# A change to a kernel

A Trainium2 kernel in Tile. Each change is traced through the code before it is run; then its result is given, and at the end why.

## The inputs

The reference program's inputs, by name, type and shape:

~~~text
x: float32 [4, 1024, 512]
cond_1024: float32 [4, 512]
mask_BxS_bf1: bool [4, 1024]
L0_cond_torus_dist: float32 [1, 1024, 1024]
L0_cond_ln1_g: float32 [512]
L0_cond_ln1_b: float32 [512]
L0_cond_Wqkv: float32 [512, 1536]
L0_cond_Wout: float32 [512, 512]
L0_cond_torus_scale: float32 [16]
L0_cond_ln2_g: float32 [512]
L0_cond_ln2_b: float32 [512]
L0_cond_W1: float32 [512, 2048]
L0_cond_b1: float32 [2048]
L0_cond_W2: float32 [2048, 512]
L0_cond_b2: float32 [512]
L0_cond_Wt: float32 [512, 1024]
L0_cond_bt: float32 [1024]
L1_cond_g1: float32 [512]
L1_cond_w_ada1: float32 [1024, 512]
L1_cond_b_ada1: float32 [1024]
L1_cond_w_qkv: float32 [1536, 512]
L1_cond_b_qkv: float32 [1536]
L1_cond_w_proj: float32 [512, 512]
L1_cond_b_proj: float32 [512]
L1_cond_g2: float32 [512]
L1_cond_w_ada2: float32 [1024, 512]
L1_cond_b_ada2: float32 [1024]
L1_cond_w_fc1: float32 [2048, 512]
L1_cond_b_fc1: float32 [2048]
L1_cond_w_fc2: float32 [512, 2048]
L1_cond_b_fc2: float32 [512]
~~~

## The kernel

This version passes the check below. Parts that the changes do not touch are left out, as marked.

~~~python
from collections import namedtuple
from contextlib import ExitStack
import concourse.bass as bass
import concourse.tile as tile
from concourse import mybir
from concourse._compat import with_exitstack
from concourse.masks import make_identity
F32 = mybir.dt.float32
BF16 = mybir.dt.bfloat16
U8 = mybir.dt.uint8
AF = mybir.ActivationFunctionType
ALU = mybir.AluOpType
AX = mybir.AxisListType
PSUM = bass.MemoryType.PSUM
DRAM = bass.MemoryType.DRAM
P = 128
B, L, D, H, F = 4, 1024, 512, 16, 2048
HD = D // H
KT = D // P
FT = F // P
FH = FT // 2
LT = L // P
NT = B * LT
NHG = D // P
HPG = H // NHG
QC = 256
NQ = QC // P
EPS = 1e-5
RMS_EPS = 1e-6
FMAX = 3.0e38
BIG = 1e30
MAGIC = 12582912.0
SCALE = float(HD) ** -0.5
ALL = {
    mybir.EngineType.PE, mybir.EngineType.DVE, mybir.EngineType.Activation, mybir.EngineType.Pool
}
Order = namedtuple("Order", "evict exps block back even odd")
ORDER_L0 = Order(("AAAA", "AAAD"), ((1, 2), (1, 2)), 2, (1, 2), (1, 2, 3, 5, 6, 7), (3, 6))
ORDER_L1 = Order(("AADA", "AAAD"), ((1, 2), (2, 2)), 0, (0, 2), (2, 6, 7), (2, 3, 6, 7))
@with_exitstack
def two_blocks(ctx: ExitStack, tc: tile.TileContext, a: dict, out: bass.AP):
    nc = tc.nc
    const = ctx.enter_context(tc.tile_pool(name="const", bufs=1))
    dram = ctx.enter_context(tc.tile_pool(name="dram", bufs=1, space=DRAM))
    def row(pool, name, parts=P, tag=None):
        v = a[name]
        t = pool.tile([parts, v.shape[0]], F32, name=f"row_{name}", tag=tag or f"row_{name}")
        nc.scalar.dma_start(t, v.partition_broadcast(parts))
        return t
    ident = const.tile([P, P], F32, name="ident")
    make_identity(nc, ident)
    identb = const.tile([P, P], BF16, name="identb")
    nc.vector.tensor_copy(identb, ident)
    ones = const.tile([P, P], F32, name="ones")
    nc.gpsimd.memset(ones, 1.0)
    onesb = const.tile([P, P], BF16, name="onesb")
    nc.gpsimd.memset(onesb, 1.0)
    eps_ln = const.tile([P, 1], F32, name="eps_ln")
    nc.gpsimd.memset(eps_ln, EPS)
    eps_rms = const.tile([P, 1], F32, name="eps_rms")
    nc.gpsimd.memset(eps_rms, RMS_EPS)
    vectors = {
        "L0_cond_bt": 2 * KT, "L0_cond_ln1_g": KT, "L0_cond_ln1_b": KT, "L0_cond_ln2_g": KT,
        "L0_cond_ln2_b": KT, "L0_cond_b1": FT,
    }
    nv = sum(vectors.values())
    vrows = const.tile([nv, P], F32, name="vrows")
    vcols = const.tile([P, nv], F32, name="vcols")
    tscale = const.tile([P, H], F32, name="tscale")
    columns, at = [], 0
    for n in vectors.values():
        columns.append(vcols[:, at : at + n])
        at += n
    btc, g1c, b1c, g2c, b2c, bf1c = columns
    def load_vectors():
        at = 0
        for name, n in vectors.items():
            nc.scalar.dma_start(vrows[at : at + n, :], a[name].rearrange("(t p) -> t p", p=P))
            at += n
        nc.scalar.dma_start(tscale, a["L0_cond_torus_scale"].partition_broadcast(P))
    mod_a = const.tile([P, KT, B], F32, name="mod_a")
    mod_b = const.tile([P, KT, B], F32, name="mod_b")
    ada_rows = {
        n: [dram.tile([2, D], F32, name=f"ada{n}_{b}") for b in range(B)] for n in (1, 2)
    }
    squares = const.tile([P, NT], F32, name="squares")
    wf1 = dram.tile([P, KT, F], BF16, name="wf1_q")
    wf2 = dram.tile([P, FT, D], BF16, name="wf2_q")
    w1s = dram.tile([P, FH, 7, 2, P], F32, name="w1s")
    w2s = dram.tile([P, 4, FH, D // 2], F32, name="w2s")
    x1, x2, x3 = (
        [dram.tile([P, D], F32, name=f"x{n}_{t}") for t in range(NT)] for n in (1, 2, 3)
    )
    def copy(i, o, x):
        if i % 2:
            nc.vector.tensor_copy(o, x)
        else:
            nc.scalar.copy(o, x)
    def norm_stats(small, xs):
        n = len(xs)
        mv = small.tile([P, n, 2], F32, name="mv")
        for i, x in enumerate(xs):
            st = small.tile([P, 6], F32, name="bnst")
            nc.vector.bn_stats(st, x)
            nc.vector.bn_aggr(mv[:, i, :], st)
        rstd = small.tile([P, n], F32, name="rstd")
        nc.scalar.activation(rstd, mv[:, :, 1], AF.Sqrt, bias=eps_ln)
        nc.vector.reciprocal(rstd, rstd)
        return mv, rstd
    def quantise(small, src, dst, wmean, deq, engine=nc.vector):
        am = small.tile([src.shape[0], 1], F32, name="am")
        nc.vector.tensor_reduce(am, src, AX.X, ALU.max, apply_absolute_value=True)
        s = factors(small, am, wmean, deq)
        engine.tensor_scalar(src, src, s, MAGIC, ALU.mult, ALU.add)
        nc.gpsimd.tensor_scalar(dst, src, 1.0, -MAGIC, ALU.mult, ALU.add)
    def factors(small, am, wmean, deq):
        n = am.shape[0]
        nc.vector.tensor_scalar(am, am, EPS, 1.0 / 127.0, ALU.max, ALU.mult)
        s = small.tile([n, 1], F32, name="qs")
        nc.vector.reciprocal(s, am)
        nc.vector.tensor_scalar_mul(deq, am, wmean[:n])
        return s
    def ternary(stage, small, psum, mean, src, dst):
        shape = list(src[0].shape)
        size = shape[1] * shape[2]
        def load(view):
            w = stage.tile([P, 2 * D], F32, name="wpiece", tag="wpiece")[:, :size]
            nc.sync.dma_start(w.rearrange("p (m n) -> p m n", m=shape[1]), view)
            return w
        part = small.tile([P, len(src)], F32, name="part", tag="part")
        w = load(src[0])
        for t in range(len(src)):
            yield
            after = load(src[t + 1]) if t + 1 < len(src) else None
            nc.vector.tensor_reduce(
                part[:, t : t + 1], w, AX.X, ALU.add, apply_absolute_value=True
            )
            w = after
        yield
        tot = psum.tile([P, len(src)], F32, name="tot", tag="mm")
        nc.tensor.matmul(tot, lhsT=ones, rhs=part, start=True, stop=True)
        nc.vector.tensor_reduce(mean, tot, AX.X, ALU.add)
        nc.vector.tensor_scalar(mean, mean, 1.0 / (len(src) * P * size), EPS, ALU.mult, ALU.max)
        s = small.tile([P, 1], F32, name="ws", tag="ws")
        nc.vector.reciprocal(s, mean)
        w = load(src[0])
        for t in range(len(src)):
            yield
            after = load(src[t + 1]) if t + 1 < len(src) else None
            nc.vector.tensor_scalar(w, w, s, 1.0, ALU.mult, ALU.min)
            nc.vector.tensor_scalar(w, w, -1.0, MAGIC, ALU.max, ALU.add)
            if isinstance(dst[t], tuple):
                q = stage.tile([P, 2 * D], BF16, name="wpiece_q", bufs=1)[:, :size]
# ... lines 154 to 161 left out
    def attention(pools, parts, softmax, clean, masked, pieces, early, guarded, order, aside, last):
        small, pts, ots, op, ps_s, ps_mm, ps_acc = pools
        begin, half, exp = softmax
        stats, prep, qkv, project = parts
        heads, sums, pt, es, lows, o_tiles, mask, accs = {}, {}, {}, {}, {}, {}, {}, {}
        def start(u, j):
            es[u, j] = begin(u[0], u[1], u[2] * NQ + u[3], j)
        def scores(u, c):
            b, hg, qc, qi = u
            qt = qc * NQ + qi
            if c == 0:
                if qi == 0:
                    sums[b, hg, qc] = small.tile([P, NQ, HPG], F32, name="sums")
                lows[u] = small.tile([P, HPG, 2], F32, name="low")
            qT, kT, _ = heads[b, hg]
            s = [ps_s.tile([P, 512], F32, name="scores", tag="s") for _ in range(HPG)]
            for j in range(HPG):
                rows = slice(j * HD, (j + 1) * HD)
                nc.tensor.matmul(
                    s[j], lhsT=qT[rows, bass.ts(qt, P)], rhs=kT[rows, bass.ts(c, 512)],
                    start=True, stop=mask[b] is None,
                )
            if mask[b] is not None:
                for j in range(HPG):
                    row1 = slice(j * HD, j * HD + 1)
                    nc.tensor.matmul(
                        s[j], lhsT=onesb[row1, :], rhs=mask[b][row1, bass.ts(c, 512)],
                        start=False, stop=True,
                    )
            for j in range(HPG):
                half(es[u, j], lows[u][:, j, :], c, s[j])
        def weigh(u, j):
            exp(es[u, j], lows[u][:, j, 1:2], sums[u[:3]][:, u[3], j : j + 1])
        def turn(u, j, h2, engine):
            b, hg, qc, qi = u
            if qi == 0:
                pt[b, hg, qc, j, h2] = pts.tile([P, LT // 2, QC], F32, name="pt", tag=f"pt{h2}")
            tr = ps_mm.tile([P, LT // 2, P], F32, name="tr", tag="mm")
            for k in range(LT // 2):
                nc.tensor.transpose(
                    tr[:, k, :], es[u, j][:, bass.ts(h2 * (LT // 2) + k, P)], ident
                )
            engine(pt[b, hg, qc, j, h2][:, :, bass.ts(qi, P)], tr)
        def product(pair, k):
            b, hg, qc = pair
            if k == 0:
                accs[pair] = ps_acc.tile([P, 2, QC], F32, name="acc", tag="acc")
            acc, v = accs[pair][:, 0, :], heads[b, hg][2]
            for j in range(HPG):
                nc.tensor.matmul(
                    acc[j * HD : (j + 1) * HD, :],
                    lhsT=v[:, k, j * HD : (j + 1) * HD],
                    rhs=pt[b, hg, qc, j, k // (LT // 2)][:, k % (LT // 2), :],
                    start=(k == 0), stop=(k == LT - 1),
                )
        def take(pair):
            o_t = ots.tile([P, QC], F32, name="o_t")
            clean(o_t, accs[pair][:, 0, :])
            r = sums.pop(pair)
            nc.vector.reciprocal(r, r)
            if guarded:
                nc.vector.tensor_scalar_max(r, r, 0.0)
            return pair, o_t, r
        def back(pair, o_t, r):
# ... lines 226 to 229 left out
            for q in range(NQ):
                if hg == 0:
                    o_tiles[b, qc * NQ + q] = op.tile([P, D], F32, name="o")
                nc.vector.tensor_tensor(
# ... lines 234 to 236 left out
                    tr[:, q, :].rearrange("p (j d) -> p j d", j=HPG),
                    r[:, q, :].unsqueeze(2).to_broadcast([P, HPG, HD]),
                    ALU.mult,
                )
# ... lines 241 to 249 left out
        SL = 8
        n_stats, n_prep, n_qkv, n_proj, n_begun, late = pieces
        plan = {}
        def spread(gen, n, first, last):
            slots = [
                s for s in range(first, last)
                if s % SL in (order.odd if s // SL % 2 else order.even)
            ]
            for p in range(n):
                plan.setdefault(slots[p * len(slots) // n], []).append((gen, 1))
            plan.setdefault(last - 1, []).append((gen, 1000))
        def in_turn(*gens):
            gens = list(gens)
            while gens:
                gen = gens.pop(0)
                for free in gen:
                    yield free
                    if free:
                        gens.append(gen)
                        break
# ... lines 270 to 292 left out
        for gen, n in ((stats(0), 1000), (begun, n_begun), (prep(0), 1000)):
            for _ in range(n):
                if next(gen, None) is None:
                    break
        for s, n in enumerate(late):
            plan.setdefault(s, []).insert(0, (begun, n))
        mask[0] = masked(0)
        for j in range(HPG):
            start(units[0], j)
        ready = None
        with tc.manual_schedule(engines=ALL):
            for i in range(end + (3 if last else nu)):
                now = units[i] if i < end else None
                old = units[i - 1] if 0 < i <= end else None
                pair = units[i - 3][:3] if i % 2 and 3 <= i < end + 3 else None
                for c in range(2):
                    if now:
# ... lines 310 to 318 left out
                    for k in range(4):
# ... lines 320 to 326 left out
                        for exp_of, at in zip(exps, order.exps[c]):
                            if at == k:
                                weigh(*exp_of)
                        if ready and (c, k) == order.back and not pair:
                            back(*ready)
                            ready = None
                        for gen, n in plan.get(SL * i + 4 * c + k, ()):
                            for _ in range(n):
                                if next(gen, None) is None:
                                    break
                    if i + 1 < end:
                        after = units[i + 1]
                        if c == 0 and after[0] not in mask:
                            mask[after[0]] = masked(after[0])
                        for j in (0, 1) if c == 0 else (2, 3):
                            start(after, j)
        return o_tiles
    def exponentials(e, low, total):
        nc.scalar.activation(e, e, AF.Exp, bias=low, scale=-1.0, accum_out=total)
    def turned_input(hT, b, k, c, xs, psum):
        tr = psum.tile([P, 4, P], F32, name="tr_x", tag="mm")
        for i in range(4):
            nc.tensor.transpose(tr[:, i, :], xs[i][:, bass.ts(k, P)], ident)
        nc.scalar.activation(
            hT[:, k, bass.ts(c, 512)], tr.rearrange("p t q -> p (t q)"), AF.Identity,
            scale=mod_a[:, k, b : b + 1], bias=mod_b[:, k, b : b + 1],
        )
    with ExitStack() as st:
        wp = st.enter_context(tc.tile_pool(name="l0w", bufs=1))
        wqkv = wp.tile([P, KT, 3 * D], F32, name="wqkv")
        wout = wp.tile([P, KT, D], F32, name="wout")
        xp = st.enter_context(tc.tile_pool(name="l0x", bufs=5))
        def load_x(b, t):
            x = xp.tile([P, D], F32, name="x_in")
            nc.sync.dma_start(x, a["x"][b, bass.ts(t, P), :])
            return x
        tmp = st.enter_context(tc.tile_pool(name="l0t", bufs=2))
        hp = st.enter_context(tc.tile_pool(name="l0h", bufs=1))
        qkvp = st.enter_context(tc.tile_pool(name="l0qkv", bufs=2))
        dp = st.enter_context(tc.tile_pool(name="l0d", bufs=2))
        sp = st.enter_context(tc.tile_pool(name="l0s", bufs=9))
        small = st.enter_context(tc.tile_pool(name="l0small", bufs=4))
        ps_s = st.enter_context(tc.tile_pool(name="l0ps_s", bufs=4, space=PSUM))
        ps_mm = st.enter_context(tc.tile_pool(name="l0ps_mm", bufs=3, space=PSUM))
        ps_acc = st.enter_context(tc.tile_pool(name="l0ps_acc", bufs=1, space=PSUM))
        with tc.tile_pool(name="mod", bufs=1) as ap, tc.manual_schedule(engines=ALL):
            TQ = 2 * D // 4
            gT = ap.tile([P, KT, 32], F32, name="gT")
            nc.gpsimd.memset(gT, 0.0)
            c0 = ap.tile([P, KT, B], F32, name="c0")
            x0 = ap.tile([P, 4, D], F32, name="x0")
            xs = [x0[:, t, :] for t in range(4)]
            wt = ap.tile([P, KT, 2 * D], F32, name="wt")
            def load_wt(queue, c):
                queue.dma_start(
                    wt[:, bass.ts(c, 2), :],
                    a["L0_cond_Wt"].rearrange("(t p) n -> p t n", p=P)[:, bass.ts(c, 2), :],
                )
            nc.sync.dma_start(c0, a["condT"].rearrange("(t p) b -> p t b", p=P))
            nc.sync.dma_start(
                x0, a["x"][0].rearrange("(t p) d -> p t d", p=P)[:, :4, :]
            )
            load_wt(nc.scalar, 0)
            load_wt(nc.sync, 1)
            load_vectors()
            xs += [load_x(0, t) for t in range(4, LT)]
            wq = a["L0_cond_Wqkv"].rearrange("(t p) (m n) -> p t m n", p=P, m=3)
            wq_sb = wqkv.rearrange("p t (m n) -> p t m n", m=3)
            for m in range(3):
                nc.sync.dma_start(wq_sb[:, :, m, :P], wq[:, :, m, :P])
            m0 = tmp.tile([P, L], U8, name="m8", bufs=1)
            nc.sync.dma_start(m0, a["mask"][0].partition_broadcast(P))
            dist0 = dp.tile([P, L], F32, name="dist")
            nc.sync.dma_start(dist0, a["L0_cond_torus_dist"][0, :P, :])
            for m in range(3):
                nc.sync.dma_start(wq_sb[:, :, m, P:], wq[:, :, m, P:])
            nc.sync.dma_start(wout, a["L0_cond_Wout"].rearrange("(t p) n -> p t n", p=P))
            nc.scalar.activation(gT[:, :, :B], c0, AF.Gelu_apprx_tanh)
            mv = ap.tile([P, LT, 2], F32, name="mv0")
            rstd = ap.tile([P, LT], F32, name="rstd0")
            def measure(t):
                bn = small.tile([P, 6], F32, name="bnst")
                nc.vector.bn_stats(bn, xs[t])
                nc.vector.bn_aggr(mv[:, t, :], bn)
            def normed(ts):
                at = slice(ts[0], ts[-1] + 1)
                nc.scalar.activation(rstd[:, at], mv[:, at, 1], AF.Sqrt, bias=eps_ln)
                nc.vector.reciprocal(rstd[:, at], rstd[:, at])
                for t in ts:
                    nc.vector.tensor_scalar(
                        xs[t], xs[t], mv[:, t, 0:1], rstd[:, t : t + 1],
                        ALU.subtract, ALU.mult,
                    )
            def rows_normed(c):
                for t in range(4 * c, 4 * c + 4):
                    measure(t)
                normed(range(4 * c, 4 * c + 4))
            rows_normed(0)
            v_ps = ps_mm.tile([P, nv], F32, name="v_ps", tag="mm")
            nc.tensor.transpose(v_ps, vrows, ident[:nv, :nv])
            nc.vector.tensor_copy(vcols, v_ps)
            tp4 = ps_mm.tile([P, TQ], F32, name="tp4", tag="mm")
            for k in range(KT):
                for j in range(4):
                    nc.tensor.matmul(
                        tp4[bass.ts(j, 32), :], lhsT=gT[:, k, :],
                        rhs=wt[:, k, bass.ts(j, TQ)], start=(k == 0), stop=(k == KT - 1),
                    )
            tpr = ap.tile([P, TQ], F32, name="tpr")
            nc.vector.tensor_copy(tpr, tp4)
            tp_ps = ps_mm.tile([P, TQ // P, 4, 32], F32, name="tp_ps", tag="mm")
            for n in range(TQ // P):
                nc.tensor.transpose(
                    tp_ps[:, n].rearrange("p j b -> p (j b)"), tpr[:, bass.ts(n, P)], ident
                )
            tp = ap.tile([P, 2 * KT, B], F32, name="tp")
            nc.vector.tensor_tensor(
                tp.rearrange("p (j n) b -> p j n b", j=4),
                tp_ps.rearrange("p n j b -> p j n b")[:, :, :, :B],
                btc.rearrange("p (j n) -> p j n", j=4).unsqueeze(3).to_broadcast(
                    [P, 4, TQ // P, B]
                ),
                ALU.add,
            )
            for o, v in ((mod_a, g1c), (mod_b, b1c)):
                nc.vector.scalar_tensor_tensor(
                    o, tp[:, :KT, :], 1.0, v.unsqueeze(2).to_broadcast([P, KT, B]),
                    ALU.add, ALU.mult,
                )
            nc.vector.tensor_tensor(mod_b, mod_b, tp[:, KT:, :], ALU.add)
            hT0 = hp.tile([P, KT, L], F32, name="hT")
            for k in range(KT):
                turned_input(hT0, 0, k, 0, xs[:4], ps_mm)
            rows_normed(1)
        pts = st.enter_context(tc.tile_pool(name="l0pt", bufs=6))
        op = st.enter_context(tc.tile_pool(name="l0o", bufs=LT))
        hT, rows, xs0 = {0: hT0}, {}, xs[4:]
        def masked(b):
            if b == 0:
                m8 = m0
            else:
                m8 = tmp.tile([P, L], U8, name="m8", bufs=1)
                nc.sync.dma_start(m8, a["mask"][b].partition_broadcast(P))
            m = tmp.tile([P, L], BF16, name="maskb")
            nc.gpsimd.tensor_scalar(m, m8, -BIG, BIG, ALU.mult, ALU.add)
            return m
        def stats(b):
            if b == 0:
                return
            mv = small.tile([P, LT, 2], F32, name="mv")
            for t in range(LT):
                st = small.tile([P, 6], F32, name="bnst")
                nc.vector.bn_stats(st, load_x(b, t))
                nc.vector.bn_aggr(mv[:, t, :], st)
                yield True
            rstd = small.tile([P, LT], F32, name="rstd")
            nc.scalar.activation(rstd, mv[:, :, 1], AF.Sqrt, bias=eps_ln)
            nc.vector.reciprocal(rstd, rstd)
            rows[b] = mv, rstd
            yield True
        def prep(b):
            if b == 0:
                for k in range(KT):
                    turned_input(hT[b], b, k, 1, xs0, ps_mm)
                    yield True
                return
            mv, rstd = rows.pop(b)
            hT[b] = hp.tile([P, KT, L], F32, name="hT")
            xs = []
            for t in range(LT):
                x = load_x(b, t)
                nc.vector.tensor_scalar(
                    x, x, mv[:, t, 0:1], rstd[:, t : t + 1], ALU.subtract, ALU.mult
                )
                xs.append(x)
                yield True
                if t % 4 < 3:
                    continue
                yield True
                yield True
                for k in range(KT):
                    turned_input(hT[b], b, k, t // 4, xs, ps_mm)
                    yield True
                xs = []
        def qkv(b, hg, heads):
            qT = qkvp.tile([P, L], F32, name="qT")
            kT = qkvp.tile([P, L], F32, name="kT")
            v = qkvp.tile([P, LT, P], F32, name="v")
            heads[b, hg] = qT, kT, v
            for half in range(2):
                for n, o in ((0, qT), (1, kT)):
                    mm = ps_mm.tile([P, 512], F32, name="qk_ps", tag="mm")
                    for k in range(KT):
                        nc.tensor.matmul(
                            mm,
                            lhsT=wqkv[:, k, bass.ds(n * D + hg * P, P)],
                            rhs=hT[b][:, k, bass.ts(half, 512)],
                            start=(k == 0),
                            stop=(k == KT - 1),
                        )
                        if k < KT - 1:
                            yield False
                    if n == 0:
                        nc.scalar.mul(o[:, bass.ts(half, 512)], mm, -SCALE)
                    else:
                        nc.vector.tensor_copy(o[:, bass.ts(half, 512)], mm)
                    yield True
                mm = ps_mm.tile([P, 4, P], F32, name="v_ps", tag="mm")
                for i in range(4):
                    for k in range(KT):
                        nc.tensor.matmul(
                            mm[:, i, :],
                            lhsT=hT[b][:, k, bass.ts(half * 4 + i, P)],
                            rhs=wqkv[:, k, bass.ds(2 * D + hg * P, P)],
                            start=(k == 0),
                            stop=(k == KT - 1),
                        )
                    if i < 3:
                        yield False
                nc.scalar.copy(v[:, half * 4 : half * 4 + 4, :], mm)
                yield True
        dists, ahead = {}, [dist0]
        def begin(b, hg, qt, j):
            if j == 0:
                if ahead:
                    dists[qt] = ahead.pop()
                else:
                    dists[qt] = dp.tile([P, L], F32, name="dist")
                    nc.sync.dma_start(dists[qt], a["L0_cond_torus_dist"][0, bass.ts(qt, P), :])
            h = hg * HPG + j
            e = sp.tile([P, L], F32, name="e")
            nc.gpsimd.tensor_scalar(
                e, dists[qt], tscale[:, h : h + 1], 1.0, ALU.mult, ALU.mult
            )
            return e
        def half_l0(e, low, c, s):
            e = e[:, bass.ts(c, 512)]
            nc.vector.tensor_tensor_reduce(
                out=e, in0=s, in1=e, op0=ALU.add, op1=ALU.min, scale=1.0,
                scalar=low[:, 0:1] if c else 3.0e38, accum_out=low[:, c : c + 1],
            )
        def clean(o, x):
            nc.vector.tensor_scalar(o, x, -FMAX, FMAX, ALU.max, ALU.min)
        def project(b, o_tiles):
            def turned(t):
                o = o_tiles.pop((b, t))
                tr = ps_mm.tile([P, KT, P], F32, name="tr_ot", tag="mm")
                for k in range(KT):
                    nc.tensor.transpose(tr[:, k, :], o[:, bass.ts(k, P)], ident)
                oT = tmp.tile([P, KT, P], F32, name="oT")
                copy(t, oT, tr)
                return oT
            oT = turned(0)
            yield True
            for t in range(LT):
                x = load_x(b, t)
                after = turned(t + 1) if t + 1 < LT else None
                yield True
                mm = ps_mm.tile([P, D], F32, name="out_ps", tag="mm")
                for k in range(KT):
# ... lines 587 to 590 left out
                    if k == 1:
                        yield False
                nc.vector.tensor_tensor(x, mm, x, ALU.add)
                nc.sync.dma_start(x1[b * LT + t], x)
                oT = after
                yield True
        def sums():
            sub, add = ALU.subtract, ALU.add
            w1 = a["L0_cond_W1"].rearrange("(c k p) (f n) -> p c k f n", c=2, p=P, f=2)
            w2 = a["L0_cond_W2"].rearrange("(f t p) (d n) -> p f t d n", f=2, p=P, d=2)
            def quarters(views):
                q = tmp.tile([P, 4, P], F32, name="quarters", bufs=1)
                for at, view in views:
                    nc.sync.dma_start(q[:, at, :], view)
                return q
            def combine(q, steps):
                for o, x, y, op in steps:
                    nc.gpsimd.tensor_tensor(q[:, o, :], q[:, x, :], q[:, y, :], op)
            for f in range(FH):
                for k in range(2):
# ... lines 611 to 613 left out
                    ])
                    yield True
                    nc.sync.dma_start(w1s[:, f, :2, k, :], q[:, 0:4:3, :])
                    nc.sync.dma_start(w1s[:, f, 6, k, :], q[:, 2, :])
                    yield True
                    combine(q, ((2, 1, 2, add), (1, 0, 1, sub), (0, 2, 0, sub), (3, 3, 0, sub)))
                    nc.sync.dma_start(w1s[:, f, 2:6, k, :], q)
                    yield True
            for f in range(FH):
                for n in range(2):
# ... lines 624 to 626 left out
                    ])
                    yield True
                    combine(q, ((0, 1, 0, sub), (1, 3, 1, sub), (3, 3, 0, sub), (2, 2, 3, sub)))
                    nc.sync.dma_start(w2s[:, :, f, bass.ts(n, P)], q)
                    yield True
        attention(
            (small, pts, tmp, op, ps_s, ps_mm, ps_acc), (stats, prep, qkv, project),
            (begin, half_l0, exponentials), clean, masked,
            (LT + 1, LT + 2 * KT + 4, 24, 1 + 3 * LT, 12, [2] * 6), early=False, guarded=True,
            order=ORDER_L0, aside=(sums(), 10 * FH), last=None,
        )
    w1p = ctx.enter_context(tc.tile_pool(name="l1w", bufs=1))
    wq1 = w1p.tile([P, KT, NHG, 3 * P], BF16, name="wq1")
    wp1 = w1p.tile([P, KT, D], BF16, name="wp1")
    bq = row(w1p, "b_qkv")
    mv2 = w1p.tile([P, NT, 2], F32, name="mv2")
    rms2 = w1p.tile([P, NT], F32, name="rms2")
    means = {n: w1p.tile([P, 1], F32, name=f"mean_{n}") for n in ("q", "p", "a1", "a2", 1, 2)}
    xqT, deqs = {}, {}
    def modulate(pool, tag, x, rstd, rows):
        xn = pool.tile([P, D], F32, name="xn", tag=tag)
        nc.vector.scalar_tensor_tensor(xn, x, rstd, rows[:, 0, :], ALU.mult, ALU.mult)
        nc.gpsimd.tensor_tensor(xn, xn, rows[:, 1, :], ALU.add)
        return xn
    def ada_load(pool, n, b, tag="ada"):
        t = pool.tile([P, 2, D], F32, name="ada", tag=tag)
        for i in range(2):
            nc.sync.dma_start(t[:, i, :], ada_rows[n][b][i].partition_broadcast(P))
        return t
    def row_scale(b, n):
        at = slice(b * LT, (b + n) * LT)
        mean, r = mv2[:, at, 0], rms2[:, at]
        nc.vector.tensor_tensor(r, mean, mean, ALU.mult)
        nc.vector.tensor_tensor(r, r, mv2[:, at, 1], ALU.add)
        nc.scalar.activation(r, r, AF.Sqrt, bias=eps_rms)
        nc.vector.reciprocal(r, r)
    def turn_bf16(psum, q, dst, tag="mm"):
        tr = psum.tile([P, KT, P], BF16, name="tr_q", tag=tag)
        for k in range(KT):
            nc.tensor.transpose(tr[:, k, :], q[:, bass.ts(k, P)], identb)
        nc.scalar.copy(dst, tr)
    def quantised_input(n, b, source, scale, pools, engine):
        adap, xp, xn_place, tmp, small, psum, home = pools
        rows = ada_load(adap, n, b)
        xqT[n, b] = home.tile([P, KT, L], BF16, name="xqT")
        deqs[n, b] = w1p.tile([P, LT], F32, name="deqs", bufs=2)
        xns, xqs = {}, {}
        for t in range(LT + 4):
            if t < LT:
                at = b * LT + t
                x = xp.tile([P, D], F32, name="xr")
                nc.sync.dma_start(x, source[at])
                xns[t] = modulate(*xn_place, x, scale[:, at : at + 1], rows)
            if 0 <= t - 2 < LT:
                xqs[t - 2] = tmp.tile([P, D], BF16, name="xq")
# ... lines 682 to 685 left out
            if 0 <= t - 4 < LT:
                turn_bf16(psum, xqs.pop(t - 4), xqT[n, b][:, :, bass.ts(t - 4, P)])
            yield True
    TB = 4
    TC = TB * P // 2
    with ExitStack() as st:
        hidp = st.enter_context(tc.tile_pool(name="f0hid", bufs=FH))
        w1ring = st.enter_context(tc.tile_pool(name="f0w1", bufs=2))
        w2ring = st.enter_context(tc.tile_pool(name="f0w2", bufs=6))
        wp = st.enter_context(tc.tile_pool(name="f0w", bufs=1))
        hp = st.enter_context(tc.tile_pool(name="f0h", bufs=1))
        cp = st.enter_context(tc.tile_pool(name="f0c", bufs=2))
        xp = st.enter_context(tc.tile_pool(name="f0x", bufs=TB))
        xin = st.enter_context(tc.tile_pool(name="f0xin", bufs=2))
        tmp = st.enter_context(tc.tile_pool(name="f0t", bufs=3))
        stage = st.enter_context(tc.tile_pool(name="f0st", bufs=3))
        adap = st.enter_context(tc.tile_pool(name="f0ada", bufs=1))
        small = st.enter_context(tc.tile_pool(name="f0small", bufs=2))
        ps_mm = st.enter_context(tc.tile_pool(name="f0ps", bufs=2, space=PSUM))
        ps_p = st.enter_context(tc.tile_pool(name="f0ps_p", bufs=2, space=PSUM))
        b2r = row(wp, "L0_cond_b2")
        def groups(name, m):
            view = a[name].rearrange("(t p) n -> p t n", p=P)
            return [view[:, bass.ts(t, m), :] for t in range(view.shape[1] // m)]
        def modulation(n, cqT, c_deq):
            wb = adap.tile([P, KT, 2 * D], BF16, name="wada")
# ... lines 712 to 716 left out
            deq = adap.tile([B, 1], F32, name="deq_a")
            nc.vector.tensor_tensor(deq, c_deq, means[f"a{n}"][:B], ALU.mult)
            for half in range(2):
                bias = adap.tile([B, D], F32, name="bias")
# ... lines 721 to 724 left out
                emb = adap.tile([B, D], F32, name="emb", tag="cond")
                yield
                yield
                e_ps = ps_mm.tile([B, D], F32, name="e_ps", tag="mm")
# ... lines 729 to 738 left out
        def beside():
            yield from ternary(
                stage, small, ps_mm, means["q"],
                [g[:, :, bass.ts(h, 6 * P)] for g in groups("w_qkv", 1) for h in range(2)],
                [
                    wq1[:, k, bass.ts(h, 2), :].rearrange("p g n -> p (g n)").unsqueeze(1)
                    for k in range(KT) for h in range(2)
                ],
            )
            c = adap.tile([B, D], F32, name="cond", tag="cond")
            nc.sync.dma_start(c, a["cond_1024"])
            one = adap.tile([P, 1], F32, name="one")
            nc.gpsimd.memset(one, 1.0)
            yield
            cq = adap.tile([B, D], BF16, name="cq")
            c_deq = adap.tile([B, 1], F32, name="c_deq")
            quantise(small, c, cq, one, c_deq)
            yield
            cqT_ps = ps_mm.tile([P, KT, B], BF16, name="cqT_ps", tag="mm")
            for k in range(KT):
                nc.tensor.transpose(cqT_ps[:, k, :], cq[:, bass.ts(k, P)], identb[:B, :B])
            cqT = adap.tile([P, KT, B], BF16, name="cqT")
# ... lines 761 to 767 left out
            yield from ternary(
                stage, small, ps_mm, means[1],
                [g[:, :, bass.ts(h, 2 * D)] for g in groups("w_fc1", 1) for h in range(2)],
                [(wf1[:, k : k + 1, bass.ts(h, 2 * D)], None) for k in range(KT) for h in range(2)],
            )
            yield from ternary(
                stage, small, ps_mm, means[2], groups("w_fc2", 2),
                [(wf2[:, bass.ts(t, 2), :], None) for t in range(FH)],
            )
            yield
# ... lines 778 to 782 left out
        def load(blk):
            xs = [xp.tile([P, 2, D], F32, name="xr") for _ in range(2)]
            for i in range(TB):
                nc.sync.dma_start(xs[i // 2][:, i % 2], x1[blk * TB + i])
            return xs
        def norm(xs):
            mv, rstd = norm_stats(small, [xs[i // 2][:, i % 2] for i in range(TB)])
            xh = []
            for i in range(TB):
                x = tmp.tile([P, D], F32, name="xh", bufs=4)
# ... lines 793 to 801 left out
        def turn(xh, hT, k):
            tr = ps_mm.tile([P, TB, P], F32, name="tr", tag="mm")
            for i in range(TB):
                nc.tensor.transpose(tr[:, i, :], xh[i][:, bass.ts(k, P)], ident)
            nc.vector.tensor_scalar(
                hT[k // 2][:, k % 2].rearrange("p h q -> p (h q)"),
                tr.rearrange("p t q -> p (t q)"),
                g2c[:, k : k + 1], b2c[:, k : k + 1], ALU.mult, ALU.add,
            )
        def input_tiles():
            return [hp.tile([P, 2, 2, TC], F32, name=f"hT{n}") for n in range(2)]
        def input_sums(hT):
            b11, b12, b21, b22 = (hT[i][:, :, j, :] for i in range(2) for j in range(2))
            t2, t3, t4 = (hp.tile([P, 2, TC], F32, name=f"t{n}") for n in (2, 3, 4))
            sub = ALU.subtract
            nc.vector.tensor_tensor(t3, b22, b12, sub)
            nc.vector.tensor_tensor(b12, b12, b11, sub)
            nc.vector.tensor_tensor(t2, b22, b12, sub)
            nc.vector.tensor_tensor(t4, b21, t2, sub)
            return {1: b11, 2: b21, 3: b22, 4: t4, 5: b12, 6: t2, 7: t3}
        w2v = a["L0_cond_W2"].rearrange("(f t p) n -> p f t n", f=2, p=P)
        def load_w1(f):
            w = {}
            for at, numbers in ((0, (1, 2)), (2, (6, 7, 5)), (5, (3, 4))):
                n = len(numbers)
                t = w1ring.tile([P, n, 2, P], F32, name=f"w1_{at}")
                nc.sync.dma_start(t, w1s[:, f, at : at + n])
                w |= {number: t[:, i] for i, number in enumerate(numbers)}
            return w
        def load_w2(n, h):
            w = w2ring.tile([P, 2, TC], F32, name="w2q")
            if n in (1, 2, 3):
                i, j = {1: (0, 0), 2: (1, 0), 3: (1, 1)}[n]
                view = w2v[:, i, bass.ts(h, 2), bass.ts(j, TC)]
            else:
                view = w2s[:, {5: 0, 7: 1, 4: 2, 6: 3}[n], bass.ts(h, 2), :]
            nc.sync.dma_start(w, view)
            return w
        def bank(n):
            return ps_p.tile([P, 2, TC], F32, name=f"p{n}", bufs=1 + (n in "yz"))
        def part(name, bufs=2):
            return cp.tile([P, 2, TC], F32, name=name, bufs=bufs)
        def both(x):
            return x.unsqueeze(1).to_broadcast([P, 2, TC])
        order = 1, 2, 6, 7, 5, 3, 4
        w1s_ahead, w2s_ahead = [], []
        def ahead_w1(f):
            w1s_ahead.append(load_w1(f))
        def ahead_w2(at, h):
            if at < len(order):
                w2s_ahead.extend(load_w2(order[at], q) for q in (2 * h, 2 * h + 1))
        def first(f, moving, more):
# ... lines 854 to 859 left out
            def product(n, o):
                for k in range(2):
                    nc.tensor.matmul(
                        o, lhsT=w[n][:, k, :], rhs=moving[n][:, k, :], start=k == 0, stop=k == 1
                    )
            def gelu(x, half, o):
                at = f + half * FH
                nc.scalar.activation(o, x, AF.Gelu_apprx_tanh, bias=bf1c[:, at : at + 1])
                return o
            h = {n: hidp.tile([P, TC], F32, name=f"a{n}") for n in range(1, 8)}
# ... lines 870 to 894 left out
        def block(xs, moving, steps, more):
            done = 0
            def step():
                nonlocal done
                for do in steps.get(done, ()):
                    do()
                done += 1
                if done % 2:
                    next(work, None)
            hid = []
            for f in range(FH):
                hid.append(first(f, moving, more or f + 1 < FH))
                next(work, None)
            def second(n, name):
                w = [w2s_ahead.pop(0) for _ in range(FH // 2)]
                p = bank(name)
                for t in range(2):
                    ahead_w2(order.index(n) + 1, t)
                    for f in range(FH):
                        nc.tensor.matmul(
                            p[:, t], lhsT=hid[f][n][:, bass.ts(t, P)], rhs=w[f // 2][:, f % 2],
                            start=f == 0, stop=f == FH - 1,
                        )
                    step()
                return p
# ... lines 920 to 944 left out
        def finish(blk, xs):
            for i in range(TB):
                nc.sync.dma_start(x2[blk * TB + i], xs[i // 2][:, i % 2])
        def measure(blk, xs):
            for i in range(TB):
                bn = small.tile([P, 6], F32, name="bnst")
                nc.vector.bn_stats(bn, xs[i // 2][:, i % 2])
                nc.vector.bn_aggr(mv2[:, blk * TB + i, :], bn)
        nblk = NT // TB
        now, after = {}, {}
# ... lines 955 to 961 left out
        ahead_w1(0)
        with tc.manual_schedule(engines=ALL):
            done = None
            for blk in range(nblk):
                steps = {}
                if done:
                    steps[0] = [lambda d=done: measure(*d)]
                if blk + 1 < nblk:
                    def rows(blk=blk):
                        after["x"] = load(blk + 1)
                    def normed():
                        after["h"] = norm(after["x"])
                    def turned(k):
                        if k == 0:
                            after["hT"] = input_tiles()
                        turn(after["h"], after["hT"], k)
                    def summed():
                        after["t"] = input_sums(after["hT"])
                    steps[2], steps[5], steps[12] = [rows], [normed], [summed]
                    for k in range(KT):
                        steps[8 + k] = [lambda k=k: turned(k)]
                block(now["x"], now["t"], steps, blk + 1 < nblk)
                finish(blk, now["x"])
                done = blk, now["x"]
                now = dict(after)
            measure(*done)
            for _ in work:
                pass
    st = ctx.enter_context(ExitStack())
    cp = st.enter_context(tc.tile_pool(name="a1c", bufs=1))
    sp = st.enter_context(tc.tile_pool(name="a1s", bufs=9))
    op = st.enter_context(tc.tile_pool(name="a1o", bufs=LT))
    tmp = st.enter_context(tc.tile_pool(name="a1t", bufs=3))
    xp = st.enter_context(tc.tile_pool(name="a1x", bufs=5))
    small = st.enter_context(tc.tile_pool(name="a1small", bufs=4))
    bp = row(cp, "L1_cond_b_proj")
    rms3 = cp.tile([P, NT], F32, name="rms3")
    banks = {}
    def row_scale3(b, n):
        at = slice(b * LT, (b + n) * LT)
        nc.scalar.activation(rms3[:, at], squares[:, at], AF.Sqrt, bias=eps_rms, scale=1.0 / D)
        nc.vector.reciprocal(rms3[:, at], rms3[:, at])
    def load_x2(b, t):
        x = xp.tile([P, D], F32, name="xr")
        nc.sync.dma_start(x, x2[b * LT + t])
        return x
    def project(b, o_tiles):
        oqs, oqTs, deq, xs = {}, {}, {}, {}
        for t in range(LT + 4):
            if t < LT:
                oqs[t] = tmp.tile([P, D], BF16, name="xq")
                deq[t] = small.tile([P, 1], F32, name="deq")
# ... lines 1014 to 1016 left out
            if 0 <= t - 1 < LT:
                oqTs[t - 1] = tmp.tile([P, KT, P], BF16, name="oqT")
# ... lines 1019 to 1021 left out
            if 0 <= t - 3 < LT:
                psum, tag = banks["out"]
                mm = psum.tile([P, D], F32, name="out_ps", tag=tag)
# ... lines 1025 to 1033 left out
            if 0 <= t - 4:
                at = b * LT + t - 4
                sq = tmp.tile([P, D], BF16, name="sq", bufs=1)
                nc.scalar.activation(
                    sq, xs.pop(t - 4), AF.Square, accum_out=squares[:, at : at + 1]
                )
            yield True
    with ExitStack() as inner:
        hp = inner.enter_context(tc.tile_pool(name="a1h", bufs=1))
        adap = inner.enter_context(tc.tile_pool(name="a1ada", bufs=1))
        pts = inner.enter_context(tc.tile_pool(name="a1pt", bufs=6))
        qkvp = inner.enter_context(tc.tile_pool(name="a1qkv", bufs=2))
        utmp = inner.enter_context(tc.tile_pool(name="a1u", bufs=3))
        ps_s = inner.enter_context(tc.tile_pool(name="a1ps_s", bufs=4, space=PSUM))
        ps_mm = inner.enter_context(tc.tile_pool(name="a1ps_mm", bufs=3, space=PSUM))
        ps_acc = inner.enter_context(tc.tile_pool(name="a1ps_acc", bufs=1, space=PSUM))
        banks["turned"] = banks["out"] = ps_mm, "mm"
        row_scale(1, B - 1)
        def first_of_ffn():
            row_scale3(0, B - 1)
            pools = adap, xp, (utmp, "xn"), utmp, small, ps_mm, w1p
            yield from quantised_input(2, 0, x3, rms3, pools, nc.gpsimd)
        def stats(b):
            return iter(())
        def prep(b):
            home = hp if b % 2 else w1p
            pools = adap, xp, (utmp, "xn"), utmp, small, ps_mm, home
            return quantised_input(1, b, x2, rms2, pools, nc.gpsimd) if b else iter(())
        def qkv(b, hg, heads):
            qkT = qkvp.tile([P, 2, L], F32, name="qkT")
            v = qkvp.tile([P, LT, P], F32, name="v")
# ... lines 1065 to 1067 left out
            for pair in range(LT // 2 + 1):
                if pair < LT // 2:
                    qk = qks[pair] = utmp.tile([P, 2, 3 * P], F32, name="qk", bufs=2)
                    for i in range(2):
                        t = pair * 2 + i
                        mm = ps_mm.tile([P, 3 * P], F32, name="qkv_ps", tag="mm")
# ... lines 1074 to 1082 left out
                        nc.gpsimd.tensor_copy(v[:, t, :], qk[:, i, 2 * P :])
                        yield True
                if pair == 0:
                    continue
                qk = qks.pop(pair - 1)
                tr = ps_mm.tile([P, 2, 2, P], F32, name="tr_qk", tag="mm")
# ... lines 1089 to 1093 left out
                )
                yield True
        def begin(b, hg, qt, j):
            return sp.tile([P, L], F32, name="e")
        def half_l1(e, low, c, s):
            nc.vector.tensor_scalar(
                e[:, bass.ts(c, 512)], s, -SCALE, low[:, 0:1] if c else 3.0e38,
                ALU.mult, ALU.min, accum_out=low[:, c : c + 1],
            )
        o_tiles = attention(
            (small, pts, utmp, op, ps_s, ps_mm, ps_acc), (stats, prep, qkv, project),
            (begin, half_l1, exponentials), nc.scalar.copy, lambda b: None,
            (0, LT + 4, 12, LT + 4, 8, [1] * 4), early=True, guarded=False, order=ORDER_L1, aside=None,
            last=(first_of_ffn(), LT + 4),
        )
    w1 = [sp.tile([P, F], BF16, name="e") for _ in range(KT)]
    w2 = [sp.tile([P, KT, D], BF16, name="e") for _ in range(KT)]
    for k in range(KT):
        nc.sync.dma_start(w1[k], wf1[:, k, :])
    with ExitStack() as inner:
        wp = inner.enter_context(tc.tile_pool(name="f1w", bufs=1))
        b1r = row(wp, "L1_cond_b_fc1")
        b2r = row(wp, "L1_cond_b_fc2")
        magic = wp.tile([P, 1], F32, name="magic")
        nc.gpsimd.memset(magic, MAGIC)
        small = inner.enter_context(tc.tile_pool(name="f1small", bufs=6))
        ps_h = inner.enter_context(tc.tile_pool(name="f1ps_h", bufs=2, space=PSUM))
        ps_tr = inner.enter_context(tc.tile_pool(name="f1ps_tr", bufs=2, space=PSUM))
        ps_o = inner.enter_context(tc.tile_pool(name="f1ps_o", bufs=2, space=PSUM))
        banks["turned"], banks["out"] = (ps_tr, "tr"), (ps_o, "o")
        adap = inner.enter_context(tc.tile_pool(name="f1ada", bufs=2))
        fp = inner.enter_context(tc.tile_pool(name="f1t", bufs=3))
        xfp = inner.enter_context(tc.tile_pool(name="f1x", bufs=LT + 2))
        rows, xs, xns, xqs, xqTs, hs, hqs, hqTs, outs = {}, {}, {}, {}, {}, {}, {}, {}, {}
        HALF = F // 2
        def normed(t):
            xs[t] = xfp.tile([P, D], F32, name="xr")
            nc.sync.dma_start(xs[t], x3[t])
            if t < LT:
                xqTs[t] = xqT[2, 0][:, :, bass.ts(t, P)], deqs[2, 0][:, t : t + 1]
                return
            if t % LT == 0:
                rows[t // LT] = ada_load(adap, 2, t // LT)
            xns[t] = modulate(fp, "xn", xs[t], rms3[:, t : t + 1], rows[t // LT])
        def quantised(t):
            if t < LT:
                return
            xn = xns.pop(t)
            am = small.tile([P, 1], F32, name="am")
            nc.vector.tensor_reduce(am, xn, AX.X, ALU.max, apply_absolute_value=True)
            deq = small.tile([P, 1], F32, name="deq_x")
            s = factors(small, am, means[1], deq)
            nc.scalar.activation(xn, xn, AF.Identity, bias=magic, scale=s)
            xq = fp.tile([P, D], BF16, name="xq")
            nc.scalar.activation(xq, xn, AF.Copy, bias=-MAGIC)
            xqs[t] = xq, deq
        def turned(t):
            if t < LT:
                return
            xq, deq = xqs.pop(t)
            tr = ps_tr.tile([P, KT, P], BF16, name="tr_x", tag="tr")
            for k in range(KT):
                nc.tensor.transpose(tr[:, k, :], xq[:, bass.ts(k, P)], identb)
            xqT = fp.tile([P, KT, P], BF16, name="xqT")
            nc.scalar.copy(xqT, tr)
            xqTs[t] = xqT, deq
        def hidden(t, half):
            xqT, deq = xqTs[t]
            if half == 0:
                hs[t] = fp.tile([P, F], F32, name="h")
            mm = ps_h.tile([P, 2, 512], F32, name="h_ps")
# ... lines 1165 to 1177 left out
        def hidden_quantised(t):
            h = hs.pop(t)
            am = small.tile([P, 1], F32, name="am")
            nc.vector.tensor_reduce(am, h, AX.X, ALU.max, apply_absolute_value=True)
            deq = small.tile([P, 1], F32, name="deq_h")
            s = factors(small, am, means[2], deq)
            nc.gpsimd.tensor_scalar(h, h, s, MAGIC, ALU.mult, ALU.add)
            hq = fp.tile([P, F], BF16, name="hq")
            nc.gpsimd.tensor_scalar(hq, h, 1.0, -MAGIC, ALU.mult, ALU.add)
            hqs[t] = hq, deq
        def hidden_turned(t):
            hq, deq = hqs.pop(t)
            hqT = fp.tile([P, FT, P], BF16, name="hqT")
            for half in range(2):
                tr = ps_tr.tile([P, FT // 2, P], BF16, name="tr_h", tag="tr")
                for k in range(FT // 2):
                    nc.tensor.transpose(
                        tr[:, k, :], hq[:, bass.ts(half * (FT // 2) + k, P)], identb
                    )
                nc.scalar.copy(hqT[:, bass.ts(half, FT // 2), :], tr)
            hqTs[t] = hqT, deq
        def second(t):
            hqT, deq = hqTs.pop(t)
            mm = ps_o.tile([P, D], F32, name="o_ps", tag="o")
            for k in range(FT):
                nc.tensor.matmul(
                    mm, lhsT=hqT[:, k, :], rhs=w2[k // KT][:, k % KT, :],
                    start=(k == 0), stop=(k == FT - 1),
                )
            outs[t] = mm, deq
        def stored(t):
            mm, deq = outs.pop(t)
            x = xs.pop(t)
            nc.vector.scalar_tensor_tensor(x, mm, deq, x, ALU.mult, ALU.add)
            nc.gpsimd.tensor_tensor(x, x, b2r, ALU.add)
            nc.sync.dma_start(out[t // LT, bass.ts(t % LT, P), :], x)
        left = project(B - 1, o_tiles)
        with tc.manual_schedule(engines=ALL):
            for i in range(-3, NT + 4):
                def step(part, t, *more):
                    if 0 <= t < NT:
                        part(t, *more)
# ... lines 1220 to 1229 left out
                if i >= 0:
                    next(left, None)
                if i == 2 * LT:
                    row_scale3(B - 1, 1)
                step(normed, i + 3)
                step(second, i - 2)
_PLAIN = [
# ... lines 1237 to 1242 left out
def kernel(**inputs):
    import numpy as _np
    import concourse.bacc as _bacc
    from concourse.bass_utils import run_bass_kernel_spmd as _run
    given = {k: _np.asarray(v) for k, v in inputs.items()}
    host = {k: given[k] for k in _PLAIN}
    host["condT"] = given["cond_1024"].T
    host["mask"] = given["mask_BxS_bf1"].view(_np.uint8)
    host["L1_cond_w_ada1"] = given["L1_cond_w_ada1"].T
    host["L1_cond_w_ada2"] = given["L1_cond_w_ada2"].T
# ... lines 1253 to 1258 left out
    host["w_fc2"] = given["L1_cond_w_fc2"].T
    nc = _bacc.Bacc("TRN2", target_bir_lowering=False, num_devices=1)
    arrays, args = {}, {}
    for name, v in host.items():
        v = _np.ascontiguousarray(v)
        arrays[f"in_{name}_dram"] = v
        args[name] = nc.dram_tensor(
            f"in_{name}_dram", v.shape, mybir.dt.from_np(v.dtype), kind="ExternalInput"
        ).ap()
    out = nc.dram_tensor("out_0_dram", (B, L, D), F32, kind="ExternalOutput").ap()
    with tile.TileContext(nc) as tc:
        two_blocks(tc, args, out)
    r = _run(nc, [arrays], core_ids=[0])
    return r.results[0]["out_0_dram"]
~~~

## The check

Each version is built for the chip and then run in the instruction-level simulator with its race detector on. The run must end, and the outputs must be finite and agree with the reference within bounds. A version can fail by a data race, a semaphore race, a deadlock, NaN or inf, wrong values, a read of memory that it has not written, or a refusal by the build. The simulator fills memory that was never written with NaN and refuses most reads of bytes that still belong to an earlier tile. Tile gives a tile its slot at its first write; tiles of one tag take their slots in the order in which the code first writes them, while other ready work may be reordered; a deadlock over slots is found when the kernel is built.

## Change 1, to the kernel above

~~~diff
--- before.py
+++ after.py
@@ -37,8 +37,24 @@
 Order = namedtuple("Order", "evict exps block back even odd")
 ORDER_L0 = Order(("AAAA", "AAAD"), ((1, 2), (1, 2)), 2, (1, 2), (1, 2, 3, 5, 6, 7), (3, 6))
 ORDER_L1 = Order(("AADA", "AAAD"), ((1, 2), (2, 2)), 0, (0, 2), (2, 6, 7), (2, 3, 6, 7))
+def two_blocks(tc: tile.TileContext, a: dict, out: bass.AP):
+    nc = tc.nc
+    with tc.tile_pool(name="flag", bufs=1) as pool:
+        rows = pool.tile([1, B * L // 2], mybir.dt.uint16, name="pairs")
+        nc.sync.dma_start(
+            rows[:, :].bitcast(U8), a["mask"].rearrange("b l -> (b l)").unsqueeze(0)
+        )
+        least = pool.tile([1, 1], mybir.dt.int32, name="least")
+        nc.vector.tensor_reduce(least, rows, AX.X, ALU.min)
+        whole = nc.values_load(
+            least, min_val=0, max_val=257, skip_runtime_bounds_check_because="pairs of bytes 0, 1"
+        )
+    with tc.If(whole == 257) as cond:
+        program(tc, a, out, masked_keys=False)
+    with cond.Else():
+        program(tc, a, out, masked_keys=True)
 @with_exitstack
-def two_blocks(ctx: ExitStack, tc: tile.TileContext, a: dict, out: bass.AP):
+def program(ctx: ExitStack, tc: tile.TileContext, a: dict, out: bass.AP, masked_keys: bool):
     nc = tc.nc
     const = ctx.enter_context(tc.tile_pool(name="const", bufs=1))
     dram = ctx.enter_context(tc.tile_pool(name="dram", bufs=1, space=DRAM))
@@ -467,6 +483,8 @@
             else:
                 m8 = tmp.tile([P, L], U8, name="m8", bufs=1)
                 nc.sync.dma_start(m8, a["mask"][b].partition_broadcast(P))
+            if not masked_keys:
+                return None
             m = tmp.tile([P, L], BF16, name="maskb")
             nc.gpsimd.tensor_scalar(m, m8, -BIG, BIG, ALU.mult, ALU.add)
             return m
~~~

### Trace

1. The diff, hunk by hunk.
- Hunk 1a: a new undecorated `two_blocks(tc, a, out)` opens pool `flag` (bufs=1) with tile `pairs`, [1, 2048] uint16 (4 KiB in one partition), and tile `least`, [1, 1] int32. It adds one DMA on the sync queue, one VectorE reduce and one `values_load` into a register value `whole`.
- Hunk 1b: `tc.If(whole == 257)` holds one trace of the program with `masked_keys=False`; `cond.Else()` holds another with `True`.
- Hunk 1c: the old body becomes `program(ctx, tc, a, out, masked_keys)` and keeps `@with_exitstack`.
- Hunk 2: the first block's `masked(b)` returns None, after its `m8` load, when `masked_keys` is false. Tags `m8` and `maskb` of pool `l0t` and the mask matmul in `scores` are touched.

2. Python plumbing. The decorator line is a context line that follows the new function, so it decorates `program`. It supplies `ctx`, and the calls pass `tc, a, out, masked_keys=...`. `kernel` still calls `two_blocks(tc, args, out)`, which has exactly those three parameters. `program` is resolved at call time, after the module has defined it. `masked` is nested inside `program`, so it sees `masked_keys`. The names close.

3. The flag DMA. `rows[:, :].bitcast(U8)` turns [1, 2048] of two bytes into [1, 4096] of one byte. The source is `a["mask"].rearrange("b l -> (b l)").unsqueeze(0)`: B·L = 4·1024 = 4096, so [1, 4096]. The host array is `.view(_np.uint8)`, so both sides are uint8 and no cast is asked of the sync queue, where the Trainium skill allows none. The transfer is one contiguous run, well under the descriptor limit. All 4096 bytes of `pairs` are written before they are read, though under a one-byte view. Tile tracks accesses to the tile, so the reduce waits for the DMA.

4. The reduce. `nc.vector.tensor_reduce(least, rows, AX.X, ALU.min)` reads uint16 in SBUF, runs along the free dimension, and writes an int32. Is the arithmetic exact? The Trainium skill says VectorE computes in fp32 and integers are exact below 2^24; the largest pair is 1 + 256 = 257. Is it refused as low-precision accumulation? A minimum accumulates no rounding and the output is 4 bytes wide. No printed rule forbids it, though the builder's own test is not visible; a small residue of doubt stays here.

5. Does 257 mean that every key is kept? Pairs take the values 0, 1, 256 and 257. One zero byte anywhere makes its pair at most 256, so the minimum is 257 only when all 4096 bytes are 1. With mixed bytes the Else branch runs. The bounds `min_val=0, max_val=257` cover all cases. The bytes come from a bool-style array, so other values are not expected. The predicate has the right sense.

6. The register and the pool's end. `values_load` reads `least` while `flag` is still open. Afterwards `flag` closes and the `const` pool may take the same bytes: `ident`, for instance. Can an engine still be reading `least` when another writes there? The release of a tile depends on all its accessors, and the register load is such an accessor; the first write of the next owner waits on it. `whole` then lives in registers, not in SBUF. `values_load` is called with no engine list, and the branch needs the value on every engine that enters it. The call hands back one value usable in `tc.If`; its default engine set is not printed. That is the main unproven point.

7. The If and Else. Instructions inside are scheduled as a unit, and `cond.Else()` directly follows its If, as required. Each branch opens all its pools inside `program`, and `ctx` closes them at the return, so no pool of the first branch remains in the second. SBUF and PSUM peaks are thus those of one body; `flag` is gone before either. No tile allocated in one branch is read in the other: `x1`, `wf1`, `w1s` and the other DRAM tiles are made anew in each. Both write `out`, but only one branch executes. `tc.manual_schedule` blocks now sit inside a conditional; nothing printed bars this.

8. The body with `masked_keys=False`: is `mask[b]` handled when None? In `scores`, the first matmul has `stop=mask[b] is None`, True here, with `start=True`; the second group is under `if mask[b] is not None`. Each `s[j]` therefore gets one complete matmul per half that starts its bank, and HPG = 4 tiles fill the four `s` slots. `half_l0` then reads them. The second block already goes through this arm with `lambda b: None`. A line range of the loop around the call of `scores` is left out, lines 310 to 318 among them, and may hold calls; the mask test itself is printed.

9. Does the early None break the once-per-batch rule? `after[0] not in mask` tests the key, and `mask[after[0]] = masked(...)` stores None under it. For batch 1, unit 16·NHG trips later, the key is absent, `masked(1)` runs once and the next unit finds it. There is no repeated load.

10. The unread `m8`. In this branch `m0` is written by `nc.sync.dma_start(m0, ...)` and read by nobody; batch 1 takes the same single slot of tag `m8`. Does a release ever come? It depends on the accessors, here only the DMA, so the next load waits for that DMA's completion and then writes. Two DMAs to the same bytes are thus ordered by a semaphore and not by the queue alone. The same goes for batches 2 and 3. `maskb` has no tile at all, so no slot wait hangs on it. There is no cycle: an instruction was removed from Pool, and its removed consumers are the mask matmuls.

11. Values without the mask. In the passing form `m = m8 * -BIG + BIG`, and m8 = 1 gives -1e30 + 1e30 = 0 in fp32. The matmul with one row of `onesb` adds 0 to every score. Leaving it out keeps the same sum. `low`, `exponentials` and `guarded=True` are unaffected: `sums` are of kept keys, positive. In the Else branch the code is that of the passing version.

12. Neighbours on engines. The new reduce's next compute instruction on VectorE, in the printed order, is the `identb` copy inside the branch, which reads `ident` and not `least`. The reduce has one SBUF input, so no quadrant hazard exists. `onesb` is still set in the If branch although unread there; that is harmless. PSUM groups lose one matmul per bank and half, so `stop` comes earlier and the dependency tracker still orders matmul before VectorE's read.

13. Weighing. No race, stale read or wrong value follows from the printed lines. The riskiest new access is the read of `least` by `values_load` just before its pool closes, closed by the release that depends on every accessor of the tile and by the `with` that encloses the load. What remains is builder behaviour: the int32 minimum, and manual schedules inside a conditional. Forecast: the version passes; a refusal by the build would be the next likeliest end.

Verdict before the run: it passes the check (chance of passing: 75 in 100).

### Result

The version passed the check.

## Why change 1 passed

A near version was refused by the build:

~~~text
ValueError: Not enough space for pool "f0ada" with 19.125 kb per partition, max_allocated=0 in MemoryType.SB. There was 17.65625 kb per partition left
  Pool allocated at kernel.py:720
  line 1288, in kernel: two_blocks(tc, args, out)
  line 42, in two_blocks: with tc.tile_pool(name="flag", bufs=1) as pool:
~~~

From that version to this one:

~~~diff
--- before.py
+++ after.py
@@ -50,8 +50,8 @@
             least, min_val=0, max_val=257, skip_runtime_bounds_check_because="pairs of bytes 0, 1"
         )
-        with tc.If(whole == 257) as cond:
-            program(tc, a, out, masked_keys=False)
-        with cond.Else():
-            program(tc, a, out, masked_keys=True)
+    with tc.If(whole == 257) as cond:
+        program(tc, a, out, masked_keys=False)
+    with cond.Else():
+        program(tc, a, out, masked_keys=True)
 @with_exitstack
 def program(ctx: ExitStack, tc: tile.TileContext, a: dict, out: bass.AP, masked_keys: bool):
~~~

The place where this change could most easily have broken is SBUF space. The `flag` pool holds `pairs`, 2048 uint16 or 4096 bytes, and `least`, 4 bytes padded to 32: 4128 bytes, or 4.03125 KiB, on every partition.

In the near version both `program(...)` calls stood inside `with tc.tile_pool(name="flag", bufs=1) as pool:`, so that pool stayed reserved through the whole program. The build then refused pool `f0ada`: it needed 19.125 KiB and 17.65625 KiB were left, 1.46875 KiB short.

Here `with tc.If(whole == 257) as cond:` is dedented to the level of the pool's `with`, so `flag` closes once `whole` has been loaded. With its 4.03125 KiB back, 21.6875 KiB would be left for `f0ada`, 2.5625 KiB more than it needs. The build's acceptance confirms that it fits.

Closing early is sound because the branch uses `whole`, not the tile `least`. The deciding rule, that an open pool keeps its bytes, comes from the code and the message; the padding is Tile's.

The values hold too. The least pair is 257 only if all 4096 mask bytes are 1; each added mask term is then `-BIG + BIG`, 0, and `stop=mask[b] is None` closes the score group without the mask matmul. A run on the chip: not run.

The trace in hindsight. The forecast was right. Step 7 decided it, with "`flag` is gone before either", but gave no bytes; step 13 ranked the read of `least` as the riskiest access and left space out.

Step 9 is false: "unit 16·NHG trips later". By `qt = qc * NQ + qi` a head group has LT = 8 query tiles, so a batch has 8·NHG = 32 units, not 64; the conclusion, one call per batch, stands.

The result settles for this build and simulator the open doubts of steps 4, 6 and 7: the build's acceptance of the int32 minimum, the default engines of `values_load`, and manual schedules inside a conditional. It does not show which branch ran. Step 8 rested partly on left-out lines, and step 12's next VectorE instruction on the unprinted body of `make_identity`.

To carry over. When a small pool is opened ahead of a body that nearly fills SBUF, check whether the body is traced inside that pool's `with` or after it, and add the pool's padded bytes per partition to the tightest later pool if it is inside.
